# Transformer block with cross-attention, two-position self-attention and capacity-limited top-1 expert routing

A Trainium2 kernel in raw Bass, and a series of changes to it. Each change is traced through the code, then its result is given.

The kernel walks over eight pairs of token tiles: TensorE does the transposes and matmuls, ScalarE copies PSUM to SBUF and takes exponentials, VectorE does the attention arithmetic and normalisation statistics, and Pool computes the reciprocal roots and the result for tokens without an expert. Alongside, TensorE multiplies each expert's `w1` and `w2` into one matrix, summed over `FT` tiles in the bank `AC` and copied to `w12`. After routing, Pool scatters token rows to `xdisp` by indirect DMA, SP loads them per expert into `slots`, and TensorE, VectorE, ScalarE and Pool finish each expert before Pool scatters its rows to `out`. Every hand-over between engines is a counted semaphore, and the PSUM banks are reused under those counts.

## The inputs

The reference program's inputs, by name, type and shape:

~~~text
x: float32 [2, 1024, 256]
ctx_1024: float32 [2, 77, 256]
mask_BxS2_if1: int32 [2, 77]
L0_xattn_W: float32 [256, 256]
L0_xattn_diagonal: float32 [256]
L0_ffn_in_proj_w: float32 [768, 256]
L0_ffn_in_proj_b: float32 [768]
L0_ffn_out_proj_w: float32 [256, 256]
L0_ffn_out_proj_b: float32 [256]
L0_ffn_ln1_g: float32 [256]
L0_ffn_ln1_b: float32 [256]
L0_ffn_ln2_g: float32 [256]
L0_ffn_ln2_b: float32 [256]
L0_ffn_wg: float32 [256, 8]
L0_ffn_w1: float32 [8, 256, 1024]
L0_ffn_b1: float32 [8, 1024]
L0_ffn_w2: float32 [8, 1024, 256]
L0_ffn_b2: float32 [8, 256]
~~~

## The kernel

This version passes the check below. Parts that the changes do not touch are left out, as marked.

~~~python
from contextlib import ExitStack
import concourse.bass as bass
from concourse import mybir
ALU = mybir.AluOpType
ACT = mybir.ActivationFunctionType
AX = mybir.AxisListType
F32 = mybir.dt.float32
BF16 = mybir.dt.bfloat16
I32 = mybir.dt.int32
P = 128
EPS = 1e-5
NEG = -10000.0
K, V, Q = 0, 1, 2
def block_kernel(nc, x, ctx_in, mask, w_x, diag, w_in, b_in, w_out, b_out, g1, be1, g2, be2,
                 wg, w1, b1, w2, b2, out, xdisp):
    L, N, D = x.shape
    S2 = ctx_in.shape[1]
    E, _, FF = w1.shape
    NJ = N // P
    T = L * NJ
    DC = D // P
    FT = FF // P
    H = 4
    HD = D // H
    CAP = L * N // E
    PW = L * D
    DW = 2 * D + 2
    GATE, TOK = 2 * D, 2 * D + 1
    NTOK = 2 * L * N
    TA0 = NJ - 2
    assert L == 2 and NJ == E and DC == 2 and FT == 8 and NJ % 2 == 0 and CAP == 2 * P
    with ExitStack() as ctx:
        def sb(name, shape, dt=F32):
            return ctx.enter_context(nc.sbuf_tensor(name, shape, dt))
        def sem(name):
            return ctx.enter_context(nc.semaphore(name))
        def bank(name):
            return ctx.enter_context(nc.psum_tensor(name, [P, 512], F32))
# ... lines 39 to 111 left out
        WW = 2 * DC * FF
# ... lines 113 to 132 left out
        TA, TB, WA, WB, AC, BQ, BV, BK = [bank(n) for n in
# ... lines 134 to 158 left out
        s_var = {n: sem(f"var_{n}_ready") for n in "xhybz"}
        s_ve = {n: sem(f"vareps_{n}_ready") for n in "xhybz"}
        s_rs = {n: sem(f"rstd_{n}_ready") for n in "xhybz"}
        s_att = sem("attention_step")
        s_g, s_gsh, s_gex, s_hot, s_pos = sem("router_step"), sem("gate_shifted"), sem("gate_exp"), sem("onehot_ready"), sem("positions_psum")
        s_slot = sem("slots_ready")
        s_zn, s_zw, s_based, s_bst = [sem(n) for n in ("zn_ready", "zw_ready", "base_ready", "base_stored")]
        s_b12p = sem("b12_psum")
        s_b12r = sem("b12_ready")
        s_zd, s_scat, s_xe = sem("dispatch_zeroed"), sem("scattered"), [sem(f"xe_loaded{e}") for e in range(E)]
        s_xeTp, s_xeT, s_yep, s_ye = sem("xeT_psum"), sem("xeT_copied"), sem("ye_psum"), sem("ye_ready")
        s_z, s_nmr, s_zh, s_zg, s_zo, s_out = sem("z_step"), sem("nmr_ready"), sem("z_normed"), sem("zg_ready"), sem("out_rows_ready"), sem("out_stored")
        x_t = x.rearrange("l (j p) d -> p l j d", p=P)
        x_v = x_sb[:, :].rearrange("p (j l d) -> p l j d", l=L, d=D)
        xe_rows = xdisp.rearrange("(e s p) d -> p e s d", s=2, p=P)
        out_rows = out.rearrange("l n d -> (l n) d")
        block = ctx.enter_context(nc.Block())
        def pair(t, j):
            return t[:, bass.ds(j * PW, PW)].rearrange("p (l d) -> p l d", l=L)
        def both(t):
            return t.rearrange("p (l d) -> p l d", l=L)
        @block.sync
        def _(sp):
            for l in range(L):
                sp.dma_start(x_v[:, l, 0:1, :], x_t[:, l, 0:1, :]).then_inc(s_xl0, 16)
            sp.dma_start(w_raw[:, :, :], w_x.rearrange("(c p) d -> p c d", p=P)).then_inc(s_wx, 16)
            sp.dma_start(ctx_sb[:, :, :], ctx_in.rearrange("l s d -> s l d")).then_inc(s_ctx, 16)
            for l in range(L):
                sp.dma_start(x_v[:, l, 1:2, :], x_t[:, l, 1:2, :]).then_inc(s_xl1, 16)
            sp.dma_start(win_raw[:, :, :], w_in.rearrange("(c p) d -> p c d", p=P)).then_inc(s_win, 16)
            sp.dma_start(wo_raw[:, :, :], w_out.rearrange("(c p) d -> p c d", p=P)).then_inc(s_wo, 16)
            sp.dma_start(w1_sb[:, 0, :, :], w1[0].rearrange("(c p) f -> p c f", p=P)).then_inc(s_w1[0], 16)
            sp.dma_start(w2_sb[:, 0, :, :], w2[0].rearrange("(t p) d -> p t d", p=P)).then_inc(s_w2[0], 16)
            for n, v in (("bq", b_in[0:D]), ("bv", b_in[2 * D:3 * D]), ("bo", b_out), ("g1", g1), ("be1", be1), ("g2", g2), ("be2", be2)):
                sp.dma_start(rows[n][:, :], v.partition_broadcast(P)).then_inc(s_rows, 16)
            for l in range(L):
                sp.dma_start(x_v[:, l, 2:NJ, :], x_t[:, l, 2:NJ, :]).then_inc(s_xlr, 16)
            sp.dma_start(w1_sb[:, 1, :, :], w1[1].rearrange("(c p) f -> p c f", p=P)).then_inc(s_w1[1], 16)
            sp.dma_start(w2_sb[:, 1, :, :], w2[1].rearrange("(t p) d -> p t d", p=P)).then_inc(s_w2[1], 16)
            sp.wait_ge(s_zero, 1)
            for q in range(4):
                sp.dma_start(xdisp[q * CAP * 2:(q + 1) * CAP * 2].rearrange("(p r) d -> p (r d)", p=P), zero[:, :]).then_inc(s_zd, 16)
            sp.wait_ge(s_zd, 16 * 4)
            sp.dma_start(b12, b2.rearrange("(a e) d -> a (e d)", a=1)).then_inc(s_b2, 16)
            out_t = out.rearrange("l (j p) d -> p l j d", p=P)
            with sp.Fori(1, NJ // 2) as i:
                for par in range(2):
                    e = i * 2 + par
                    sp.wait_ge(s_w12p, e - 1)
                    sp.dma_start(w1_sb[:, par, :, :], w1[bass.ds(e, 1)].rearrange("e (c p) f -> p (e c) f", p=P)).then_inc(s_w1[par], 16)
                    sp.wait_ge(s_b12, e - 1)
                    sp.dma_start(w2_sb[:, par, :, :], w2[bass.ds(e, 1)].rearrange("e (t p) d -> p (e t) d", p=P)).then_inc(s_w2[par], 16)
                    sp.wait_ge(s_based, e - 1)
                    sp.dma_start(out_t[:, :, bass.ds(e - 2, 1), :].rearrange("p l j d -> p (l j) d"), pair(base, e - 2)).then_inc(s_bst, 16)
            for j in range(NJ - 2, NJ):
                sp.wait_ge(s_based, j + 1)
                sp.dma_start(out_t[:, :, j], pair(base, j)).then_inc(s_bst, 16)
            sp.wait_ge(s_scat, 16 * T)
            sp.wait_ge(s_w12p, E)
            sp.wait_ge(s_b12, E)
            for e in range(E):
                sp.dma_start(slots[:, e, :, :], xe_rows[:, e]).then_inc(s_xe[e], 16)
            sp.wait_ge(s_out, 16 * 2 * E)
        @block.gpsimd
        def _(pool):
            pool.memset(ident[:, :], 0.0).then_inc(s_ident0, 1)
            pool.wait_ge(s_ident0, 1)
            pool.affine_select(out=ident[:, :], in_=ident[:, :], compare_op=ALU.not_equal, fill=1.0, base=0,
                               pattern=[[-1, P]], channel_multiplier=1).then_inc(s_ident, 1)
            pool.memset(epst[:, :], EPS).then_inc(s_const, 1)
            pool.memset(mhalf[:, :], -0.5).then_inc(s_const, 1)
            pool.wait_ge(s_const, 2)
            def rstd(n, j):
                pool.wait_ge(s_var[n], j + 1)
                if n == "z" and j:
                    pool.wait_ge(s_rs[n], j)
                var, dst = (mvz[:, j, :, 1], rsz[:, j, :]) if n == "z" else (mv[n][:, :, 1], rs[n][:, :])
                pool.tensor_tensor(ve[n][:, :], var, epst[:, :], ALU.add).then_inc(s_ve[n], 1)
                pool.wait_ge(s_ve[n], j + 1)
                pool.tensor_tensor(dst, ve[n][:, :], mhalf[:, :], ALU.pow).then_inc(s_rs[n], 1)
            def constants():
                pool.memset(ones[:, :], 1.0).then_inc(s_const, 1)
                pool.memset(onesb[:, :], 1.0).then_inc(s_zw, 1)
                pool.memset(before[:, :], 1.0).then_inc(s_tri, 1)
                pool.wait_ge(s_tri, 1)
                pool.affine_select(out=before[:, :], in_=before[:, :], compare_op=ALU.is_gt, fill=0.0, base=0,
                                   pattern=[[1, P]], channel_multiplier=-1).then_inc(s_const, 1)
                for e in range(E):
                    pool.memset(rev[:, e:e + 1], float(E - e)).then_inc(s_const, 1)
                for t in range(T):
                    pool.memset(tokrow[:, t:t + 1], float(t * P - NTOK)).then_inc(s_const, 1)
            def scatter(t):
                pool.indirect_dma_start(out=xdisp, out_offset=bass.IndirectOffsetOnAxis(ap=slot[:, t:t + 1], axis=0),
                                        in_=disp[:, t, :], in_offset=None,
                                        bounds_check=E * CAP - 1, oob_is_err=False).then_inc(s_scat, 16)
            def without_expert(j):
                pool.wait_ge(s_zn, j - 1)
                pool.tensor_tensor(both(zw[:, :]), both(zn[:, :]), rows["g2"][:, :].unsqueeze(1).broadcast_to([P, L, D]), ALU.mult).then_inc(s_zw, 1)
                pool.wait_ge(s_zw, j)
                pool.tensor_tensor(pair(base, j - 2), both(zw[:, :]),
                                   disp_lj[:, bass.ds(j - 2, 1), :, D:2 * D].rearrange("p j l d -> p (j l) d"), ALU.add).then_inc(s_based, 1)
            def step(j, par, cross, proj, ahead):
                if ahead:
                    rstd("x", j + 1)
                if proj:
                    rstd("y", j - 2)
                    rstd("b", j - 2)
                if cross:
                    rstd("h", j)
                    pool.wait_ge(s_xres, j * L + L)
                    pool.tensor_tensor(disp_lj[:, bass.ds(j, 1), :, D:2 * D].rearrange("p j l d -> p (j l) d"), both(xres[:, :]),
                                       rows["be2"][:, :].unsqueeze(1).broadcast_to([P, L, D]), ALU.add).then_inc(s_xb, 1)
                    pool.wait_ge(s_h, j + 1)
                    pool.tensor_tensor(both(hb[:, par, :]), both(h_sb[:, par % 2, :]), rows["bo"][:, :].unsqueeze(1).broadcast_to([P, L, D]), ALU.add).then_inc(s_hb, 1)
                if proj:
                    without_expert(j)
            rstd("x", 0)
            constants()
            pool.wait_ge(s_rows, 16 * 7)
            step(0, 0, True, False, True)
            pool.wait_ge(s_setT, 3)
            pool.wait_ge(s_wT, 1)
            pool.wait_ge(s_lg, 1)
            pool.wait_ge(s_y1T, 1)
            pool.memset(zero, 0.0).then_inc(s_zero, 1)
            step(1, 1, True, False, True)
            with pool.Fori(1, NJ // 2 - 1) as i:
                for par in range(2):
                    step(i * 2 + par, par, True, True, True)
            step(NJ - 2, 0, True, True, True)
            step(NJ - 1, 1, True, True, False)
            pool.wait_ge(s_zd, 16 * 4)
            pool.wait_ge(s_y1c, NJ - 2)
            pool.wait_ge(s_slot, 1)
            for t in range(TA0 // 2):
                scatter(t)
            rstd("y", NJ - 2)
            rstd("b", NJ - 2)
            rstd("y", NJ - 1)
            without_expert(NJ)
            for t in range(TA0 // 2, TA0):
                scatter(t)
            rstd("b", NJ - 1)
            pool.wait_ge(s_y1c, NJ)
            pool.wait_ge(s_slot, 2)
            for t in range(TA0, T):
                scatter(t)
            without_expert(NJ + 1)
            rstd("z", 0)
            for e in range(E):
                if e + 1 < E:
                    rstd("z", e + 1)
                pool.wait_ge(s_zo, e + 1)
                if e == 0:
                    pool.wait_ge(s_bst, 16 * NJ)
                for s in range(2):
                    c = (e * 2 + s) * D
                    pool.indirect_dma_start(out=out_rows, out_offset=bass.IndirectOffsetOnAxis(ap=toki[:, e, s:s + 1], axis=0),
                                            in_=zo[:, c:c + D], in_offset=None,
                                            bounds_check=L * N - 1, oob_is_err=False).then_inc(s_out, 16)
        @block.scalar
        def _(act):
# ... lines 321 to 323 left out
            act.dma_start(b1_sb[:, :], b1).then_inc(s_small, 16)
            def copy(dst, src, done):
                act.activation(dst, src, ACT.Copy).then_inc(done, 1)
            act.wait_ge(s_wxT, 1)
# ... lines 328 to 338 left out
            def w1T_copy(j, k):
                act.wait_ge(s_wTp, j * 4 + (k + 1))
                b = (WA, WB)[k % 2]
                copy(w1T[:, 2 * k:2 * k + 2, :].rearrange("p t d -> p (t d)"), b[:, :], s_wT)
            def w12_copy(e):
                act.wait_ge(s_w12p, e + 1)
                copy(w12[:, bass.ds(e * (DC * D), DC * D)], AC[:, :], s_w12)
            def gates(n, a, b):
                act.wait_ge(s_gsh, n)
                act.activation(gex[:, a:b, :], gsh[:, a:b, :], ACT.Exp).then_inc(s_gex, 1)
            def hT_copy(j):
                act.wait_ge(s_hTp, j)
                copy(hT[:, :, :].rearrange("p c n -> p (c n)"), TA[:, :], s_hT)
            def oT_copy(j, b=TA):
                act.wait_ge(s_oTp, j - 1)
                copy(oT[:, :, :].rearrange("p c n -> p (c n)"), b[:, :], s_oT)
            def kvd_copy(j):
                act.wait_ge(s_kp, j)
                copy(kvd[:, :], BK[:, :], s_kvd)
            def pair_exp(j):
                act.wait_ge(s_pd, j)
                act.activation(pe2[:, :, :], dm[:, :, :], ACT.Exp, scale=HD ** -0.5).then_inc(s_pe2, 1)
            def y1_copies(j, par):
                act.wait_ge(s_y1Tp, j - 1)
                copy(y1T[:, :, :].rearrange("p c n -> p (c n)"), TA[:, :], s_y1T)
                copy(disp_lj[:, bass.ds(j - 2, 1), :, 0:D].rearrange("p j l d -> p (j l) d"), both(y1[:, par, :]), s_y1c)
            def xnT_copy(j):
                act.wait_ge(s_xnTp, j + 1)
                copy(xnT[:, :, :].rearrange("p c n -> p (c n)"), TB[:, :], s_xnT)
            def x1T_relu(j):
                act.wait_ge(s_x1p, j + 1)
                act.activation(x1T[:, :, :].rearrange("p c n -> p (c n)"), TB[:, :], ACT.Relu).then_inc(s_x1, 1)
            def scores_exp(j):
                act.wait_ge(s_shift, j + 1)
# ... lines 373 to 376 left out
            def probsT_copy(j):
                act.wait_ge(s_prTp, j + 1)
                copy(probsT[:, :], TB[0:S2, 256:512], s_prT)
# ... lines 380 to 394 left out
            with act.Fori(1, NJ // 2) as i:
                for par in range(2):
# ... lines 397 to 401 left out
                    xnT_copy(j)
                    oT_copy(j)
                    x1T_relu(j)
                    kvd_copy(j)
                    w1T_copy(j - 1, 2)
                    w1T_copy(j - 1, 3)
                    scores_exp(j)
                    probsT_copy(j)
                    y1_copies(j, par)
                    w12_copy(j - 1)
            w1T_copy(E - 1, 0)
            pair_exp(NJ - 1)
            w1T_copy(E - 1, 1)
            hT_copy(NJ)
            gates(1, 0, TA0)
            kvd_copy(NJ)
            oT_copy(NJ)
            w1T_copy(E - 1, 2)
            pair_exp(NJ)
            w1T_copy(E - 1, 3)
            oT_copy(NJ + 1, BQ)
            y1_copies(NJ, 0)
            w12_copy(E - 1)
            y1_copies(NJ + 1, 1)
            gates(2, TA0, T)
            def z_norm(e):
                act.wait_ge(s_nmr, e + 1)
                for s in range(2):
                    c = (e * 2 + s) * D
                    last = act.activation(zo[:, c:c + D], zt[:, c:c + D], ACT.Identity, scale=rsz[:, e, s:s + 1], bias=nmr[:, e, s:s + 1])
                last.then_inc(s_zh, 1)
            for e in range(E + 2):
                if e < E:
                    act.wait_ge(s_xeTp, e + 1)
                    copy(xeT[:, e % 4, :, :].rearrange("p c n -> p (c n)"), xeT_banks[e % 3][:, :], s_xeT)
                if e >= 2:
                    z_norm(e - 2)
        @block.vector
        def _(dve):
            def norm_stats(n, src, j, steps, at, rstd=True):
                for l in range(L):
                    dve.bn_stats(st[n][:, l, :], src[:, l, :]).then_inc(s_ln[n], 1)
                dve.wait_ge(s_ln[n], j * steps + (at + L))
                dve.tensor_copy(counts[:, :], st[n][:, :, 0])
                for l in range(L):
                    last = dve.bn_aggr(mv[n][:, l, :], st[n][:, l, :])
                last.then_inc(s_var[n], 1)
                if rstd:
                    dve.wait_ge(s_rs[n], j + 1)
            def normed(n, dst, src, l):
                return dve.tensor_scalar(dst, src, mv[n][:, l, 0:1], rs[n][:, l:l + 1], ALU.subtract, ALU.mult)
# ... lines 453 to 464 left out
            def cross_a(j):
# ... lines 466 to 471 left out
                for l in range(L):
                    dve.scalar_tensor_tensor(xres[:, l * D:(l + 1) * D], TB[:, l * D:(l + 1) * D], rsum[:, l:l + 1],
                                             x_sb[:, bass.ds(j * PW + l * D, D)], ALU.mult, ALU.add).then_inc(s_xres, 1)
                dve.wait_ge(s_xres, j * L + L)
                norm_stats("h", both(xres[:, :]), j, 3, 1, False)
# ... lines 477 to 483 left out
            def diff(j):
                dve.wait_ge(s_hT, j)
                dve.tensor_tensor(hdT[:, :, :], hT[:, :, 0:P], hT[:, :, P:2 * P], ALU.subtract).then_inc(s_hd, 1)
            NATT = 10
            def attention_bias(j):
                dve.wait_ge(s_qp, j)
                dve.tensor_tensor(qb[:, 0:D], BQ[:, 0:D], rows["bq"][:, :], ALU.add).then_inc(s_att, 1)
                dve.tensor_tensor(qb[:, D:2 * D], BV[:, D:2 * D], rows["bq"][:, :], ALU.add).then_inc(s_att, 1)
                dve.tensor_tensor(v1b[:, :], BV[:, 0:D], rows["bv"][:, :], ALU.add).then_inc(s_qv, 1)
            def attention_a(j):
                base = (j - 1) * NATT
                dve.wait_ge(s_kvd, j)
                dve.wait_ge(s_att, base + 2)
                dve.tensor_tensor(both(prod[:, :]), both(qb[:, :]), kvd[:, 0:D].unsqueeze(1).broadcast_to([P, L, D]), ALU.mult).then_inc(s_att, 1)
                dve.wait_ge(s_att, base + 3)
                dve.tensor_reduce(dsc[:, :], prod[:, :].rearrange("p (g d) -> p g d", d=HD), AX.X, ALU.add).then_inc(s_att, 1)
                dve.wait_ge(s_att, base + 4)
                dve.tensor_scalar(dm[:, 0, :], dsc[:, :], 0.0, None, ALU.min).then_inc(s_att, 1)
                dve.tensor_scalar(dm[:, 1, :], dsc[:, :], -1.0, 0.0, ALU.mult, ALU.min).then_inc(s_pd, 1)
            def attention_b(j):
                base = (j - 1) * NATT
                dve.wait_ge(s_pe2, j)
                dve.tensor_tensor(psum2[:, :], pe2[:, 0, :], pe2[:, 1, :], ALU.add).then_inc(s_att, 1)
                dve.wait_ge(s_att, base + 6)
                dve.reciprocal(prec[:, :], psum2[:, :]).then_inc(s_att, 1)
                dve.wait_ge(s_att, base + 7)
                dve.tensor_tensor(pr[:, :], pe2[:, 0, :], prec[:, :], ALU.mult).then_inc(s_att, 1)
                dve.wait_ge(s_att, base + 8)
                for l in range(L):
                    dve.tensor_tensor(prod[:, l * D:(l + 1) * D].rearrange("p (h d) -> p h d", d=HD),
                                             kvd[:, D:2 * D].rearrange("p (h d) -> p h d", d=HD),
                                             pr[:, l * H:(l + 1) * H].unsqueeze(2).broadcast_to([P, H, HD]), ALU.mult).then_inc(s_att, 1)
                dve.wait_ge(s_att, base + 10)
                if not isinstance(j, int) or j > 1:
                    dve.wait_ge(s_oTp, j - 1)
                for l in range(L):
                    dve.tensor_tensor(o_sb[:, l * D:(l + 1) * D], prod[:, l * D:(l + 1) * D], v1b[:, :], ALU.add).then_inc(s_o, 1)
            def project_a(j, par, b=TA):
                dve.wait_ge(s_prp, j - 1)
                dve.wait_ge(s_hb, j - 1)
                dve.tensor_tensor(r_sb[:, :], b[:, :], hb[:, par, :], ALU.add).then_inc(s_r, 1)
                dve.wait_ge(s_r, j - 1)
                norm_stats("y", both(r_sb[:, :]), j - 2, 4, 0, False)
            def project_b(j, par):
                dve.wait_ge(s_var["y"], j - 1)
                for l in range(L):
                    dve.scalar_tensor_tensor(rg[:, l * D:(l + 1) * D], r_sb[:, l * D:(l + 1) * D], mv["y"][:, l, 0:1],
                                             rows["g1"][:, :], ALU.subtract, ALU.mult).then_inc(s_ln["y"], 1)
                dve.wait_ge(s_rs["y"], j - 1)
                dve.wait_ge(s_ln["y"], (j - 2) * 4 + 4)
                for l in range(L):
                    last = dve.scalar_tensor_tensor(y1[:, par, l * D:(l + 1) * D], rg[:, l * D:(l + 1) * D], rs["y"][:, l:l + 1],
                                                    rows["be1"][:, :], ALU.mult, ALU.add)
                last.then_inc(s_y1, 1)
                dve.wait_ge(s_y1, j - 1)
                norm_stats("b", both(y1[:, par, :]), j - 2, 2, 0, False)
            def base_norm(j, par):
                dve.wait_ge(s_rs["b"], j - 1)
                if not isinstance(j, int) or j > 2:
                    dve.wait_ge(s_zw, j - 1)
                for l in range(L):
                    last = normed("b", zn[:, l * D:(l + 1) * D], y1[:, par, l * D:(l + 1) * D], l)
                last.then_inc(s_zn, 1)
            def logits_copy(j):
                dve.wait_ge(s_lgp, j - 1)
                dve.tensor_copy(logits[:, :, bass.ds(j - 2, 1), :].rearrange("p l j e -> p (l j) e"),
                                BK[:, 0:L * E].rearrange("p (l e) -> p l e", l=L)).then_inc(s_lg, 1)
            def bias_sum(e, loaded, par):
                dve.wait_ge(s_w2[par], loaded)
                odd = b12p[:, bass.ds(e * D, D)]
                for k in range(FT):
                    acc = (b12t[:, :], odd)[k % 2]
                    if k < 2:
                        ins = dve.tensor_scalar(acc, w2_sb[:, par, k, :], b1T[:, k, bass.ds(e, 1)], None, ALU.mult)
                    else:
                        dve.wait_ge(s_bp, e * FT + (k - 1))
                        ins = dve.scalar_tensor_tensor(acc, w2_sb[:, par, k, :], b1T[:, k, bass.ds(e, 1)], acc, ALU.mult, ALU.add)
                    ins.then_inc(s_bp, 1)
                dve.wait_ge(s_bp, e * FT + FT)
                dve.tensor_tensor(odd, odd, b12t[:, :], ALU.add).then_inc(s_b12, 1)
            def step(j, loaded, par, last=False):
                diff(j)
                if not last:
                    dve.wait_ge(s_xnTp, j + 1)
                    cross_in(j + 1)
                bias_sum(j - 1, loaded, 1 - par)
                project_a(j, par)
                scores_shift(j)
                project_b(j, par)
                attention_bias(j)
                cross_a(j)
                attention_a(j)
                cross_b(j, par)
                attention_b(j)
                base_norm(j, par)
                logits_copy(j)
            dve.wait_ge(s_xl0, 16 * L)
            cross_in(0)
            dve.wait_ge(s_small, 64)
            dve.tensor_scalar(nmask[:, :, :].rearrange("p l s -> p (l s)"), mask_i[:, :], 1.0, NEG, ALU.subtract, ALU.mult).then_inc(s_nm, 1)
            dve.wait_ge(s_w12, 1)
            dve.wait_ge(s_x2, 1)
# ... lines 586 to 613 left out
            def then(ins):
                n[0] += 1
                ins.then_inc(s_g, 1)
                dve.wait_ge(s_g, n[0])
            def choose(k, a, b):
                lg = logits[:, :, :, :].rearrange("p l j e -> p (l j) e")[:, a:b, :]
                wide = lambda t: t.unsqueeze(2).broadcast_to([P, b - a, E])
                revb = rev[:, :].unsqueeze(1).broadcast_to([P, b - a, E])
                dve.wait_ge(s_lg, (NJ - 1, NJ + 1)[k - 1])
                then(dve.tensor_reduce(gmax[:, a:b], lg, AX.X, ALU.max))
                then(dve.tensor_tensor(ismax[:, a:b, :], lg, wide(gmax[:, a:b]), ALU.is_ge))
                dve.tensor_tensor(gsh[:, a:b, :], lg, wide(gmax[:, a:b]), ALU.subtract).then_inc(s_gsh, 1)
                then(dve.tensor_tensor(rank[:, a:b, :], ismax[:, a:b, :], revb, ALU.mult))
                then(dve.tensor_reduce(first[:, a:b], rank[:, a:b, :], AX.X, ALU.max))
                dve.tensor_tensor(hot[:, a:b, :], revb, wide(first[:, a:b]), ALU.is_equal).then_inc(s_hot, 1)
            def route(k, a, b):
                dve.wait_ge(s_hot, k)
                dve.wait_ge(s_gex, k)
                then(dve.tensor_reduce(gsum[:, a:b], gex[:, a:b, :], AX.X, ALU.add))
                then(dve.reciprocal(disp[:, a:b, GATE], gsum[:, a:b]))
                dve.wait_ge(s_pos, k)
                if k == 1:
                    then(dve.tensor_scalar(disp[:, :, TOK], tokrow[:, :], TB[:, T * E:T * E + 1], None, ALU.add))
                then(dve.tensor_tensor(posh[:, a:b, :], TB[:, a * E:b * E].rearrange("p (t e) -> p t e", e=E), hot[:, a:b, :], ALU.mult))
                then(dve.tensor_reduce(loc[:, a:b], posh[:, a:b, :], AX.X, ALU.add))
                dve.tensor_scalar(over[:, a:b], loc[:, a:b], float(CAP), float(2 * E * CAP), ALU.is_ge, ALU.mult).then_inc(s_g, 1)
                n[0] += 1
                then(dve.scalar_tensor_tensor(slotf[:, a:b], first[:, a:b], -float(CAP), loc[:, a:b], ALU.mult, ALU.add))
                dve.scalar_tensor_tensor(slot[:, a:b], slotf[:, a:b], float(E * CAP), over[:, a:b], ALU.add, ALU.add).then_inc(s_slot, 1)
            diff(NJ)
            dve.wait_ge(s_const, 2 + 2 + E + T)
            choose(1, 0, TA0)
            attention_bias(NJ)
            route(1, 0, TA0)
            attention_a(NJ)
            project_a(NJ, 0)
            attention_b(NJ)
            project_b(NJ, 0)
            project_a(NJ + 1, 1, BQ)
            base_norm(NJ, 0)
            logits_copy(NJ)
            project_b(NJ + 1, 1)
            logits_copy(NJ + 1)
            choose(2, TA0, T)
            route(2, TA0, T)
            base_norm(NJ + 1, 1)
            bias_sum(E - 1, NJ // 2 * 16, 1)
            dve.wait_ge(s_b2, 16)
            for k in range(4):
                dve.wait_ge(s_b12p, k + 1)
                dve.tensor_tensor(b12[:, k * 512:(k + 1) * 512], b12_banks[k % 2][0:1, :], b12[:, k * 512:(k + 1) * 512], ALU.add).then_inc(s_b12r, 1)
            def expert_sum(e):
                dve.wait_ge(s_yep, e + 1)
                dve.tensor_scalar(toki[:, e, :], slots[:, e, :, TOK], float(NTOK), None, ALU.add).then_inc(s_z, 1)
                for s in range(2):
                    c = (e * 2 + s) * D
                    dve.scalar_tensor_tensor(zt[:, c:c + D], ye_banks[e % 3][:, s * D:(s + 1) * D], slots[:, e, s, GATE:GATE + 1],
                                             slots[:, e, s, 0:D], ALU.mult, ALU.add).then_inc(s_z, 1)
                dve.wait_ge(s_z, e * 3 + 3)
                for s in range(2):
                    c = (e * 2 + s) * D
                    dve.bn_stats(st["z"][:, s, :], zt[:, c:c + D]).then_inc(s_ln["z"], 1)
                dve.wait_ge(s_ln["z"], e * 2 + 2)
                for s in range(2):
                    last = dve.bn_aggr(mvz[:, e, s, :], st["z"][:, s, :])
                last.then_inc(s_var["z"], 1)
            def minus_mean_rstd(e):
                dve.wait_ge(s_var["z"], e + 1)
                dve.wait_ge(s_rs["z"], e + 1)
                dve.scalar_tensor_tensor(nmr[:, e, :], mvz[:, e, :, 0], -1.0, rsz[:, e, :], ALU.mult, ALU.mult).then_inc(s_nmr, 1)
            def expert_out(e):
                zs = both(zo[:, e * 2 * D:(e + 1) * 2 * D])
                dve.wait_ge(s_zh, e + 1)
                dve.tensor_tensor(zs, zs, rows["g2"][:, :].unsqueeze(1).broadcast_to([P, 2, D]), ALU.mult).then_inc(s_zg, 1)
                dve.wait_ge(s_zg, e + 1)
                dve.tensor_tensor(zs, zs, slots[:, e, :, D:2 * D], ALU.add).then_inc(s_zo, 1)
            for e in range(E + 2):
                if e < E:
                    expert_sum(e)
                if e >= 2:
                    expert_out(e - 2)
                if 1 <= e <= E:
                    minus_mean_rstd(e - 1)
        @block.tensor
        def _(pe):
            pe.wait_ge(s_ident, 1)
# ... lines 700 to 731 left out
            pe.wait_ge(s_setT, 3)
            pe.wait_ge(s_wT, 1)
            pe.wait_ge(s_y1T, 1)
            pe.wait_ge(s_lg, 1)
            pe.wait_ge(s_dn, 1)
            pe.wait_ge(s_w12, 1)
            def w1_transpose(e, k, par):
                b = (WA, WB)[k % 2]
                pe.wait_ge(s_wT, e * 4 + (k if k >= 2 else 1))
                for a in range(2):
                    for c in range(DC):
                        last = pe.transpose(b[:, a * D + c * P:a * D + (c + 1) * P], w1_sb[:, par, c, (2 * k + a) * P:(2 * k + a + 1) * P], ident[:, :])
                last.then_inc(s_wTp, 1)
            def w12_part(c, t0, t1, par):
                for t in range(t0, t1):
                    last = pe.matmul(AC[:, c * D:(c + 1) * D], w1T[:, t, c * P:(c + 1) * P], w2_sb[:, par, t, :], start=(t == 0), stop=(t == FT - 1))
                return last
            def w12_begin(e, loaded, par):
                pe.wait_ge(s_w2[par], loaded)
                pe.wait_ge(s_w12, e + 1)
                pe.wait_ge(s_wT, e * 4 + 2)
                w12_part(0, 0, 2, par)
            def transposes(b, src):
# ... lines 755 to 758 left out
            def query_value(j):
                pe.wait_ge(s_hT, j)
                if not isinstance(j, int) or j > 1:
                    pe.wait_ge(s_qv, j - 1)
                for c in range(DC):
                    pe.matmul(BQ[:, 0:D], hT[:, c, 0:P], winT[:, c, Q * D:(Q + 1) * D], start=(c == 0), stop=(c == DC - 1))
                for c in range(DC):
                    last = pe.matmul(BV[:, :], hT[:, c, P:2 * P], winT[:, c, V * D:(Q + 1) * D], start=(c == 0), stop=(c == DC - 1))
                last.then_inc(s_qp, 1)
            def key_value_diff(j):
                pe.wait_ge(s_hd, j)
                if not isinstance(j, int) or j > 1:
                    pe.wait_ge(s_kvd, j - 1)
                    pe.wait_ge(s_lg, j - 1)
                for c in range(DC):
                    last = pe.matmul(BK[:, :], hdT[:, c, :], winT[:, c, K * D:(V + 1) * D], start=(c == 0), stop=(c == DC - 1))
                last.then_inc(s_kp, 1)
            def out_projection(j, b=TA):
                pe.wait_ge(s_oT, j - 1)
                for l in range(L):
                    for c in range(DC):
                        last = pe.matmul(b[:, l * D:(l + 1) * D], oT[:, c, l * P:(l + 1) * P], woT[:, c, :], start=(c == 0), stop=(c == DC - 1))
                last.then_inc(s_prp, 1)
            def y1_transposes(j, par):
                pe.wait_ge(s_y1, j - 1)
                transposes(TA, y1[:, par, :]).then_inc(s_y1Tp, 1)
            def router_logits(j):
                pe.wait_ge(s_y1T, j)
                for l in range(L):
                    for c in range(DC):
                        last = pe.matmul(BK[:, l * E:(l + 1) * E], y1T[:, c, l * P:(l + 1) * P], wg_sb[:, c, :], start=(c == 0), stop=(c == DC - 1))
                last.then_inc(s_lgp, 1)
            def xn_transposes(j):
                pe.wait_ge(s_xn, j + 1)
                if not isinstance(j, int) or j > 0:
                    pe.wait_ge(s_xres, j * L)
                transposes(TB, xn[:, :]).then_inc(s_xnTp, 1)
            def x1_rep(j):
                pe.wait_ge(s_xnT, j + 1)
                for h in range(DC):
                    for c in range(DC):
                        last = pe.matmul(TB[:, h * L * P:(h + 1) * L * P], wT[:, c, h * P:(h + 1) * P], xnT[:, c, :], start=(c == 0), stop=(c == DC - 1))
                last.then_inc(s_x1p, 1)
            def scores(j):
                pe.wait_ge(s_x1, j + 1)
                for l in range(L):
                    for c in range(DC):
                        last = pe.matmul(TB[:, l * S2:(l + 1) * S2], x1T[:, c, l * P:(l + 1) * P], x2n[:, c, l * S2:(l + 1) * S2], start=(c == 0), stop=(c == DC - 1))
                last.then_inc(s_scp, 1)
# ... lines 808 to 817 left out
            def h_transposes(j, par):
                pe.wait_ge(s_h, j)
                if not isinstance(j, int) or j > 1:
                    pe.wait_ge(s_y1T, j - 1)
                transposes(TA, h_sb[:, 1 - par, :]).then_inc(s_hTp, 1)
            def o_transposes(j, b=TA):
                pe.wait_ge(s_o, j * L - L)
                transposes(b, o_sb[:, :]).then_inc(s_oTp, 1)
            def step(j, loaded, par):
                e = j - 1
                b = 1 - par
                pe.wait_ge(s_w1[b], loaded)
                w1_transpose(e, 0, b)
                w1_transpose(e, 1, b)
                w12_begin(e, loaded, b)
                h_transposes(j, par)
                xn_transposes(j)
                query_value(j)
                o_transposes(j)
                x1_rep(j)
                key_value_diff(j)
                out_projection(j)
                w1_transpose(e, 2, b)
                w1_transpose(e, 3, b)
                w12_part(0, 2, 4, b)
                scores(j)
                pe.wait_ge(s_wT, e * 4 + 5)
                w12_part(0, 4, 8, b)
                probs_transposes(j)
                w12_part(1, 0, 4, b)
                attended(j)
                y1_transposes(j, par)
                w12_part(1, 4, 8, b).then_inc(s_w12p, 1)
                pe.wait_ge(s_kvd, j)
                router_logits(j)
            def places(k, a, b):
                pe.wait_ge(s_hot, k)
                if k == 1:
                    pe.wait_ge(s_xres, NJ * L)
                    pe.matmul(TB[:, T * E:T * E + 1], before[:, :], onesb[:, 0:1], start=True, stop=True)
                pe.matmul(TB[:, a * E:b * E], before[:, :], hot[:, a:b, :].rearrange("p t e -> p (t e)"), start=True, stop=False)
                for t in range(b - 1):
                    f = max(t + 1, a)
                    last = pe.matmul(TB[:, f * E:b * E].rearrange("p (t e) -> p t e", e=E), onesb[:, :],
                                     hot[:, t:t + 1, :].broadcast_to([P, b - f, E]), start=False, stop=(t == b - 2))
                last.then_inc(s_pos, 1)
# ... lines 864 to 875 left out
            xn_transposes(1)
            pe.wait_ge(s_wT, 5)
            w12_part(0, 4, 6, 0)
            x1_rep(1)
# ... lines 880 to 886 left out
            attended(1)
            w12_part(1, 2, 8, 0).then_inc(s_w12p, 1)
            with pe.Fori(1, NJ // 2) as i:
                for par in range(2):
                    step(i * 2 + par, i * 16 + par * 16, par)
            pe.wait_ge(s_w1[1], NJ // 2 * 16)
            w1_transpose(E - 1, 0, 1)
            w1_transpose(E - 1, 1, 1)
            w12_begin(E - 1, NJ // 2 * 16, 1)
            h_transposes(NJ, 0)
            query_value(NJ)
            places(1, 0, TA0)
            key_value_diff(NJ)
            o_transposes(NJ)
            w1_transpose(E - 1, 2, 1)
            out_projection(NJ)
            w1_transpose(E - 1, 3, 1)
            w12_part(0, 2, 4, 1)
            pe.wait_ge(s_wT, E * 4 + 1)
            w12_part(0, 4, 8, 1)
            pe.wait_ge(s_qv, NJ)
            o_transposes(NJ + 1, BQ)
            w12_part(1, 0, 2, 1)
            out_projection(NJ + 1, BQ)
            y1_transposes(NJ, 0)
            w12_part(1, 2, 4, 1)
            pe.wait_ge(s_kvd, NJ)
            router_logits(NJ)
            w12_part(1, 4, 8, 1).then_inc(s_w12p, 1)
            y1_transposes(NJ + 1, 1)
            pe.wait_ge(s_lg, NJ)
            router_logits(NJ + 1)
            places(2, TA0, T)
            pe.wait_ge(s_b12, E)
            for k in range(4):
                if k >= 2:
                    pe.wait_ge(s_b12r, k - 1)
                b = b12_banks[k % 2]
                pe.matmul(b[0:1, :], ones[:, 0:1], b12p[:, k * 512:(k + 1) * 512], start=True, stop=True).then_inc(s_b12p, 1)
            def slots_transposed(e):
                pe.wait_ge(s_xe[e], 16)
                if e >= 3:
                    pe.wait_ge(s_xeT, e - 2)
                for c in range(DC):
                    for s in range(2):
                        last = pe.transpose(xeT_banks[e % 3][:, (c * 2 + s) * P:(c * 2 + s + 1) * P],
                                            slots[:, e, s, c * P:(c + 1) * P], ident[:, :])
                last.then_inc(s_xeTp, 1)
            pe.wait_ge(s_slot, 2)
            pe.wait_ge(s_w12, E + 1)
            pe.wait_ge(s_lg, NJ + 1)
            pe.wait_ge(s_r, NJ)
            slots_transposed(0)
            slots_transposed(1)
            for e in range(E):
                if e + 2 < E:
                    slots_transposed(e + 2)
                pe.wait_ge(s_xeT, e + 1)
                if e >= 3:
                    pe.wait_ge(s_z, (e - 2) * 3)
                if e % 2 == 0:
                    pe.wait_ge(s_b12r, e // 2 + 1)
                for s in range(2):
                    ye = ye_banks[e % 3][:, s * D:(s + 1) * D]
                    pe.matmul(ye, ones[0:1, :], b12[:, e * D:(e + 1) * D], start=True, stop=False)
                    for c in range(DC):
                        last = pe.matmul(ye, xeT[:, e % 4, c, s * P:(s + 1) * P],
                                         w12[:, (e * DC + c) * D:(e * DC + c + 1) * D], start=False, stop=(c == DC - 1))
                last.then_inc(s_yep, 1)
_INS = ["x", "ctx_1024", "mask_BxS2_if1", "L0_xattn_W", "L0_xattn_diagonal", "L0_ffn_in_proj_w", "L0_ffn_in_proj_b",
        "L0_ffn_out_proj_w", "L0_ffn_out_proj_b", "L0_ffn_ln1_g", "L0_ffn_ln1_b", "L0_ffn_ln2_g", "L0_ffn_ln2_b",
        "L0_ffn_wg", "L0_ffn_w1", "L0_ffn_b1", "L0_ffn_w2", "L0_ffn_b2"]
def kernel(**inputs):
# ... lines 960 to 964 left out
    for name in _INS:
        a = np.ascontiguousarray(inputs[name])
        arrays["in_" + name] = a
        args.append(nc.dram_tensor("in_" + name, a.shape, mybir.dt.from_np(a.dtype), kind="ExternalInput").ap())
    shape = inputs["x"].shape
    args.append(nc.dram_tensor("out_x", shape, F32, kind="ExternalOutput").ap())
    args.append(nc.dram_tensor("slot_rows", [shape[0] * shape[1], 2 * shape[2] + 2], F32, kind="Internal").ap())
# ... lines 972 to 975 left out
~~~

## The check

Each version is built for the chip and then run in the instruction-level simulator with its race detector on. The run must end, and the outputs must be finite and agree with the reference within bounds. A version can fail by a data race (a PSUM bank conflict among them), a semaphore race, a deadlock, NaN or inf, wrong values, a read of memory that it has not written, or a refusal by the build. The simulator fills memory that was never written with NaN and refuses most reads of bytes that still belong to an earlier tile.

## Change 1, to the kernel above

~~~diff
--- before.py
+++ after.py
@@ -271,7 +271,11 @@
                     pool.wait_ge(s_h, j + 1)
                     pool.tensor_tensor(both(hb[:, par, :]), both(h_sb[:, par % 2, :]), rows["bo"][:, :].unsqueeze(1).broadcast_to([P, L, D]), ALU.add).then_inc(s_hb, 1)
                 if proj:
-                    without_expert(j)
+                    pool.wait_ge(s_zn, j - 1)
+                    pool.tensor_tensor(both(zw[:, :]), both(zn[:, :]), rows["g2"][:, :].unsqueeze(1).broadcast_to([P, L, D]), ALU.mult).then_inc(s_zw, 1)
+                    pool.wait_ge(s_zw, j)
+                    pool.tensor_tensor(pair(base, j - 2), both(zw[:, :]),
+                                       disp_lj[:, bass.ds(j - 2, 1), :, D:2 * D].rearrange("p j l d -> p (j l) d"), ALU.add).then_inc(s_based, 1)
             rstd("x", 0)
             constants()
             pool.wait_ge(s_rows, 16 * 7)
@@ -290,20 +294,15 @@
             pool.wait_ge(s_zd, 16 * 4)
             pool.wait_ge(s_y1c, NJ - 2)
             pool.wait_ge(s_slot, 1)
-            for t in range(TA0 // 2):
+            for t in range(TA0):
+                if t == TA0 // 2:
+                    step(NJ, 0, False, True, False)
                 scatter(t)
-            rstd("y", NJ - 2)
-            rstd("b", NJ - 2)
-            rstd("y", NJ - 1)
-            without_expert(NJ)
-            for t in range(TA0 // 2, TA0):
-                scatter(t)
-            rstd("b", NJ - 1)
+            step(NJ + 1, 1, False, True, False)
             pool.wait_ge(s_y1c, NJ)
             pool.wait_ge(s_slot, 2)
             for t in range(TA0, T):
                 scatter(t)
-            without_expert(NJ + 1)
             rstd("z", 0)
             for e in range(E):
                 if e + 1 < E:
~~~

The change writes the body of `without_expert` into Pool's `step` and replaces the separate tail calls with `step(NJ, ...)` among the first scatters and `step(NJ + 1, ...)` before the last ones. Two things are to be checked: whether every wait in `step(NJ + 1, ...)` can be met before the remaining scatters are issued, and whether `rs["b"]` is rewritten only after `base_norm(NJ, 0)` has read it.

With `cross` and `ahead` false and j = 9, `step(NJ + 1, 1, False, True, False)` waits for `s_var["y"]` and `s_var["b"]` at 8, `s_zn` at 8, and for `s_zw` at 9 and `s_ve`, which Pool raises itself. VectorE supplies the first three in `project_a(NJ + 1, 1, BQ)`, `project_b(NJ + 1, 1)` and `base_norm(NJ + 1, 1)`. In between stand `choose(2, TA0, T)` and `route(2, TA0, T)`, fed by TensorE and ScalarE; the only wait on `s_scat` is SP's. `base_norm(NJ + 1, 1)` asks `s_rs["b"]` at 8, which Pool has just raised, and `s_zw` at 8, which is one `onesb` memset plus seven bodies for j = 2 to 8. Every wait is met without the remaining scatters.

`base_norm(NJ, 0)` reads `rs["b"]` twice, and its second `normed` raises `s_zn` to 7. Pool's `step(NJ, 0, False, True, False)` waits for that 7 before it goes on. The Trainium skill's page "PSUM — Partial Sum Buffer" calls VectorE's queue strict FIFO, so the first read is behind it too. `rstd("b", j - 2)` for j = 9 comes later in Pool's order, so both reads precede the rewrite.

Verdict: it passes the check.

Result: the version passed the check.

## Change 2, to the kernel above

~~~diff
--- before.py
+++ after.py
@@ -917,6 +917,7 @@
             pe.wait_ge(s_lg, NJ)
             router_logits(NJ + 1)
             places(2, TA0, T)
+            pe.wait_ge(s_scat, 16 * (T - 3))
             pe.wait_ge(s_b12, E)
             for k in range(4):
                 if k >= 2:
@@ -936,11 +937,11 @@
             pe.wait_ge(s_w12, E + 1)
             pe.wait_ge(s_lg, NJ + 1)
             pe.wait_ge(s_r, NJ)
-            slots_transposed(0)
-            slots_transposed(1)
+            for e in range(3):
+                slots_transposed(e)
             for e in range(E):
-                if e + 2 < E:
-                    slots_transposed(e + 2)
+                if e + 3 < E:
+                    slots_transposed(e + 3)
                 pe.wait_ge(s_xeT, e + 1)
                 if e >= 3:
                     pe.wait_ge(s_z, (e - 2) * 3)
~~~

The change adds a TensorE wait on `s_scat` before the `b12` matmuls and issues `slots_transposed` three experts ahead instead of two. Two things are to be checked: whether `s_scat` at `16 * (T - 3)` has one definite meaning while later scatters increment the same semaphore, and whether each `xeT` slot and `xeT_banks` bank is free when its next expert is written.

`T` is 16, and each `scatter(t)` adds 16 to `s_scat`, so the full count is 256. The new wait asks for `16 * (T - 3)`, which is 208, the worth of thirteen scatters. Pool issues its sixteen indirect DMAs with no wait on `s_scat` between them. The Trainium skill's page "DMA: Bandwidth & Descriptors" says that 16 engines each post their own +1, and that a count short of the full one does not tell which bytes have landed. So 208 may come from tiles 0 to 12, from tiles 3 to 15 or from a mixture. The wait has no single meaning.

`slots_transposed(e)` waits for `s_xeT` at `e - 2`, the copy that empties bank `e % 3`. Expert f's transposes now follow the matmuls of expert f - 4, the last readers of slot `f % 4`, and matmuls complete in program order. Banks and slots are free.

A chip would not be harmed by this wait, since `slots` is still held by `s_xe[e]` behind SP's wait for all 256. The detector refuses the ambiguous count: a semaphore race.

Verdict: it fails with a semaphore race.

Result: the version failed with a semaphore race.

~~~text
SemaphoreRace: PE (I-2454) waits for semaphore $204 scattered >= 208, which can be met by Pool (I-392) (incremented it to 16), Pool (I-395) (incremented it to 32), Pool (I-398) (incremented it to 48), Pool (I-417) (incremented it to 64), Pool (I-420) (incremented it to 80), Pool (I-423) (incremented it to 96), Pool (I-432) (incremented it to 112), Pool (I-435) (incremented it to 128), Pool (I-438) (incremented it to 144), Pool (I-441) (incremented it to 160), Pool (I-444) (incremented it to 176), Pool (I-447) (incremented it to 192), Pool (I-450) (incremented it to 208) and also by Pool (I-417) (incremented it to 64), Pool (I-420) (incremented it to 80), Pool (I-423) (incremented it to 96), Pool (I-432) (incremented it to 112), Pool (I-435) (incremented it to 128), Pool (I-438) (incremented it to 144), Pool (I-441) (incremented it to 160), Pool (I-444) (incremented it to 176), Pool (I-447) (incremented it to 192), Pool (I-450) (incremented it to 208), Pool (I-453) (incremented it to 224), Pool (I-456) (incremented it to 240), Pool (I-459) (incremented it to 256): on hardware the wait may pass after either.
~~~

## Change 3, to the kernel above

~~~diff
--- before.py
+++ after.py
@@ -839,7 +839,6 @@
                 out_projection(j)
                 w1_transpose(e, 2, b)
                 w1_transpose(e, 3, b)
-                w12_part(0, 2, 4, b)
                 scores(j)
                 pe.wait_ge(s_wT, e * 4 + 5)
                 w12_part(0, 4, 8, b)
@@ -894,6 +893,8 @@
             w1_transpose(E - 1, 1, 1)
             w12_begin(E - 1, NJ // 2 * 16, 1)
             h_transposes(NJ, 0)
+            pe.wait_ge(s_wT, (E - 1) * 4 + 3)
+            w12_part(0, 2, 4, 1)
             query_value(NJ)
             places(1, 0, TA0)
             key_value_diff(NJ)
~~~

The change removes `w12_part(0, 2, 4, b)` from TensorE's `step` and adds an earlier call, behind a wait on `s_wT`, for the last expert. Two things are to be checked: whether every expert's sum in `AC` takes in each of the `FT` tiles exactly once, and whether `s_wT` at `(E - 1) * 4 + 3` is reachable there and covers `w1T` tiles 2 and 3.

`pe.Fori(1, NJ // 2)` runs i = 1 to 3 with two values of `par`, so `step` handles experts 1 to 6. For chunk 0 it now has `w12_begin`, which takes tiles 0 and 1, and `w12_part(0, 4, 8, b)`, which takes tiles 4 to 7. That is six of `FT` = 8. For expert 7 the tail has tiles 0 and 1, the new call for 2 and 3, the standing `w12_part(0, 2, 4, 1)` after `w1_transpose(E - 1, 3, 1)`, then 4 to 7. That is ten terms, as only t = 0 carries `start`. Six experts lose two tiles and one counts two twice.

`w12_begin` waits for `e * 4 + 2` after the copy with k = 0, so 31 is the copy with k = 1, which fills `w1T` tiles 2 and 3. `w1T_copy(E - 1, 1)` asks `s_wTp` at 30, given by `w1_transpose(E - 1, 1, 1)` ahead of the new wait. That count is reachable and covers the tiles.

`w12_copy` moves the faulty sums from `AC` to `w12`, every wait is met, and the expert outputs are wrong.

Verdict: it gives wrong values.

Result: the version gave wrong values.

~~~text
output 0 (2, 1024, 256): relative error 8.841e-02 (under 2e-2 is asked for); farthest at (1, 4, 26): 0.005583101883530617 for 1.8166011571884155
~~~

## Change 4, to the kernel above

~~~diff
--- before.py
+++ after.py
@@ -832,6 +832,8 @@
                 w12_begin(e, loaded, b)
                 h_transposes(j, par)
                 xn_transposes(j)
+                pe.wait_ge(s_wT, e * 4 + 3)
+                w12_part(0, 2, 4, b)
                 query_value(j)
                 o_transposes(j)
                 x1_rep(j)
@@ -901,7 +903,6 @@
             w1_transpose(E - 1, 2, 1)
             out_projection(NJ)
             w1_transpose(E - 1, 3, 1)
-            w12_part(0, 2, 4, 1)
             pe.wait_ge(s_wT, E * 4 + 1)
             w12_part(0, 4, 8, 1)
             pe.wait_ge(s_qv, NJ)
~~~

The change adds an earlier `w12_part(0, 2, 4, b)`, behind a wait on `s_wT`, to TensorE's `step` and removes the last expert's call from the tail. Two things are to be checked: whether every expert's sum in `AC` takes in each of the `FT` tiles exactly once, and whether ScalarE can bring `s_wT` to `e * 4 + 3` before `query_value(j)` is issued.

`step` runs for j = 2 to 7, which is experts 1 to 6. For chunk 0 each now issues `w12_begin` with tiles 0 and 1, the new `w12_part(0, 2, 4, b)`, the old `w12_part(0, 2, 4, b)` that still stands after `w1_transpose(e, 3, b)`, and `w12_part(0, 4, 8, b)`. Only t = 0 has `start` set, so tiles 2 and 3 are added to `AC` a second time: ten terms for `FT` = 8. The tail's expert 7 keeps tiles 0 and 1 from `w12_begin` and 4 to 7 from `w12_part(0, 4, 8, 1)`, which is six terms. No expert from 1 to 7 has each tile once.

`s_wT` gains 1 per copy; `w12_begin` takes `e * 4 + 2` for the copy with k = 0, so `e * 4 + 3` is the copy with k = 1. `w1T_copy` makes that copy wait for `s_wTp` at `e * 4 + 2`, raised by `w1_transpose(e, 1, b)`, which TensorE issues before the new wait. The copy's own wait therefore needs no later TensorE work.

The run goes on with faulty products in `w12`, and the output values are wrong.

Verdict: it gives wrong values.

Result: the version gave wrong values.

~~~text
output 0 (2, 1024, 256): relative error 8.176e-02 (under 2e-2 is asked for); farthest at (1, 569, 46): -1.5197956562042236 for -3.7220630645751953
~~~
